# A change to a kernel

A Trainium2 kernel in raw Bass. Each change is traced through the code before it is run; then its result is given, and at the end why.

## The inputs

From the reference program:

~~~python
kernel_name = 'mk_vit_tower_cls_d4_tok_img768_r4_af86bf'
~~~

The reference program's inputs, by name, type and shape:

~~~text
x: float32 [64, 64, 64, 3]
cls_tok: float32 [1, 1, 192]
L0_tok_W: float32 [768, 192]
L0_tok_b: float32 [192]
L0_tok_pos_emb: float32 [16, 192]
L0_attn_qkv_w: float32 [576, 192]
L0_attn_qkv_b: float32 [576]
L0_attn_proj_w: float32 [192, 192]
L0_attn_proj_b: float32 [192]
L0_attn_q_norm_w: float32 [16]
L0_attn_k_norm_w: float32 [16]
L0_ffn_norm1_w: float32 [192]
L0_ffn_w_qkv: float32 [192, 1152]
L0_ffn_w_out: float32 [768, 192]
L0_ffn_norm2_w: float32 [192]
L0_ffn_w_router: float32 [192, 16]
L0_ffn_w_gate_up: float32 [16, 192, 768]
L0_ffn_w_down: float32 [16, 384, 192]
L1_attn_A_real: float32 [192, 64]
L1_attn_A_imag: float32 [192, 64]
L1_attn_B_mat: float32 [192, 64]
L1_attn_C_mat: float32 [192, 64]
L1_attn_log_delta: float32 [192]
L1_ffn_w1: float32 [768, 192]
L1_ffn_b1: float32 [768]
L1_ffn_alpha_w1: float32 [768]
L1_ffn_alpha_a1: float32 [192]
L1_ffn_w2: float32 [192, 768]
L1_ffn_b2: float32 [192]
L1_ffn_alpha_w2: float32 [192]
L1_ffn_alpha_a2: float32 [768]
L2_attn_qkv_w: float32 [576, 192]
L2_attn_qkv_b: float32 [576]
L2_attn_qkv_B: float32 [576, 192]
L2_attn_proj_w: float32 [192, 192]
L2_attn_proj_b: float32 [192]
L2_attn_proj_B: float32 [192, 192]
L2_ffn_moe0_W1: float32 [192, 768]
L2_ffn_moe0_b1: float32 [768]
L2_ffn_moe0_W2: float32 [768, 192]
L2_ffn_moe0_b2: float32 [192]
L2_ffn_A1_W: float32 [5, 192, 768]
L2_ffn_A1_b: float32 [5, 768]
L2_ffn_A2_W: float32 [5, 768, 192]
L2_ffn_A2_b: float32 [5, 192]
L2_ffn_G_W: float32 [6, 192, 2]
L2_ffn_mids: int32 [64]
L3_attn_sp_w: float32 [16, 192]
L3_attn_sp_b: float32 [16]
L3_attn_in_w: float32 [576, 192]
L3_attn_in_b: float32 [576]
L3_attn_out_w: float32 [192, 192]
L3_attn_out_b: float32 [192]
L3_attn_qw: float32 []
L3_ffn_Wg: float32 [192, 4]
L3_ffn_bg: float32 [4]
L3_ffn_W1: float32 [4, 192, 768]
L3_ffn_b1: float32 [4, 768]
L3_ffn_W2: float32 [4, 768, 192]
L3_ffn_b2: float32 [4, 192]
~~~

## The kernel

This version passes the check below. Parts that the changes do not touch are left out, as marked.

~~~python
from contextlib import ExitStack
import numpy as np
import concourse.bass as bass
from concourse import mybir
from concourse.alu_op_type import AluOpType as ALU
F32 = mybir.dt.float32
BF16 = mybir.dt.bfloat16
I32 = mybir.dt.int32
U32 = mybir.dt.uint32
ACT = mybir.ActivationFunctionType
AX_X = mybir.AxisListType.X
B = 64
NP = 16
N = NP + 1
T = B * N
D = 192
# ... lines 17 to 34 left out
KVH = 3
WD = 64
# ... lines 37 to 39 left out
NE = 16
EF = 384
NX = 4
MOE_TILES = (2 * T + NE * 127) // 128
TOP1_TILES = (T + NX * 127) // 128
MASKED = -1e30
class Env:
    def __init__(self, nc, ctx):
        self.nc, self.ctx, self.of_stage, self.of_next = nc, ctx, [], []
    def sb(self, name, shape, dt=F32):
        return self.ctx.enter_context(self.nc.sbuf_tensor(name, shape, dt))
    def keep_sem(self, name):
        return self.ctx.enter_context(self.nc.semaphore(name))
    def sem(self, name):
        self.of_stage.append(self.nc.alloc_semaphore(name))
        return self.of_stage[-1]
# ... lines 56 to 58 left out
    def idle_products(self, n, bank, width=512):
        for _ in range(n):
            self.nc.tensor.matmul(self.ps[bank][:, 0:width], self.ident, self.con[:, 0:width], start=True, stop=True)
# ... lines 62 to 71 left out
    def __init__(self, env, name, x, done, counts, var_banks=(1,) * NC, left=0):
        self.env, self.x, self.done, self.counts, self.var_banks = env, x, done, counts, list(var_banks)
# ... lines 74 to 91 left out
        nc, env = self.env.nc, self.env
# ... lines 93 to 96 left out
        nc, env = self.env.nc, self.env
# ... lines 98 to 101 left out
        nc, env = self.env.nc, self.env
# ... lines 103 to 107 left out
        nc, env = self.env.nc, self.env
# ... lines 109 to 117 left out
        nc, env = self.env.nc, self.env
# ... lines 119 to 125 left out
        nc, env = self.env.nc, self.env
# ... lines 127 to 129 left out
    def overlapped(self, first, second, engine, start, stop=NC, begun=False):
# ... lines 131 to 136 left out
class Weights:
    def __init__(self, env, region, name, dram):
        self.env, self.region, self.name, self.dram = env, region, name, dram
        self.allocate()
    def sb(self, n, shape, dt=F32):
        return self.region.enter_context(self.env.nc.sbuf_tensor(f"{self.name}_{n}", shape, dt))
    def sem(self, n):
        return self.env.keep_sem(f"{self.name}_{n}")
# ... lines 145 to 170 left out
        self.r1, self.r2 = self.sb("r1", [128, NF, D], BF16), self.sb("r2", [HD, 2, FF], BF16)
# ... lines 172 to 196 left out
class RouterWeights(Weights):
    def allocate(self):
        E = self.dram["wr"].shape[2]
# ... lines 200 to 210 left out
        self.E, rows = up.shape[0], up.shape[1]
        self.wu = self.sb("wu", [rows, self.E, 2, up.shape[3]])
        self.wd = self.sb("wd", [128, self.E, down.shape[1] // 128, D])
        self.w_in = [self.sem(f"w{e}_in") for e in range(self.E)]
    def load(self, sp, some=None):
# ... lines 216 to 225 left out
class Response:
    def __init__(self, env, region, dram):
        nc = env.nc
        def sb(n, shape):
            return region.enter_context(nc.sbuf_tensor("response_" + n, shape, F32))
        self.env, self.prm_dram, self.steps = env, dram["prm"], 0
# ... lines 232 to 236 left out
        self.prm_in, self.dve_step, self.act_step, self.pool_step, self.ready = (
            env.keep_sem("response_" + n) for n in ("prm_in", "dve_step", "act_step", "pool_step", "ready"))
# ... lines 239 to 251 left out
        V = nc.vector
# ... lines 253 to 255 left out
        link = self.link
# ... lines 257 to 286 left out
    def link(self, ins):
        self.dve_steps += 1
        ins.then_inc(self.dve_step, 1)
        self.dve.wait_ge(self.dve_step, self.dve_steps)
    def first_taps(self):
        V, link, t, y, prm = self.env.nc.vector, self.link, self.t, self.y, self.prm
# ... lines 293 to 305 left out
        V, link, t, y, tw, sq = self.env.nc.vector, self.link, self.t, self.y, self.tw, self.sq
# ... lines 307 to 316 left out
        V, link, t, tw, sq = self.env.nc.vector, self.link, self.t, self.tw, self.sq
# ... lines 318 to 322 left out
    def on_pool(self, pool, part):
        V, y, z, tw, sq = self.env.nc.gpsimd, self.y, self.z, self.tw, self.sq
# ... lines 325 to 328 left out
        for i, at, n in (((0, 2, 1), (0, 3, 1), (1, 4, 2), (1, 6, 2)), ((2, 8, 4), (2, 12, 4), (3, 16, 1)))[part]:
# ... lines 330 to 334 left out
            step(V.tensor_tensor(y[:, :, at:at + n], y[:, :, at:at + n], z[:, :, 0:n], ALU.subtract))
        if part == 1:
            pool.sem_inc(self.ready, 1)
# ... lines 338 to 340 left out
def stage_tokens(env, patches, w, pos, response, ahead=()):
    nc = env.nc
    with ExitStack() as ctx:
# ... lines 344 to 350 stand in the diff
        eps_ready = env.sem("eps_ready")
        ln = Norm(env, "tok_ln", env.x, placed, [2 * (c + 1) for c in range(NC)], var_banks=(1, 2, 3, 1), left=1)
        block = ctx.enter_context(nc.Block())
        @block.sync
        def _(sp):
            sp.dma_start(ws[:], w).then_inc(w_in, 16)
# ... lines 357 to 368 stand in the diff
            act.dma_start(env.vec[:], env.vec_dram).then_inc(env.vec_in, 16)
            act.dma_start(posb[:], pos).then_inc(pos_in, 16)
            act.dma_start(response.prm[:], response.prm_dram).then_inc(response.prm_in, 16)
            act.dma_start(env.con[:], env.con_dram).then_inc(env.con_in, 16)
            act.wait_ge(env.vec_in, 16)
            c3 = cols(env, "cls")[0:HD, :]
            nc.scalar.activation(env.h4[:, :, :, 0], c3[:, :, None].broadcast_to([HD, 2, B]), ACT.Copy).then_inc(cls_in, 1)
# ... lines 376 to 399 left out
        def _(dve):
# ... lines 401 to 404 left out
            nc.vector.tensor_tensor(posb[:], posb[:], tb[:, :, None].broadcast_to([HD, 2, NP]), ALU.add).then_inc(posb_ready, 1)
            dve.wait_ge(posb_ready, 1)
            for c in range(NC):
                for m in range(2):
                    dve.wait_ge(embedded, 2 * c + m + 1)
                    src = env.ps[2 * c + m][0:HD, 0:IC * NP].rearrange("p (i n) -> p i n", n=NP)
                    nc.vector.tensor_tensor(env.h4[:, m, c * IC:(c + 1) * IC, 1:N], src,
                                            posb[:, m, None, :].broadcast_to([HD, IC, NP]), ALU.add).then_inc(placed, 1)
# ... lines 413 to 427 left out
        def _(pool):
            pool.memset(zero[:], 0.0).then_inc(zero_ready, 1)
# ... lines 430 to 433 left out
def stage_narrow_attention(env, name, weights, rms=False, quantum=False, response=None, ahead=(), before=None, left=0, first_rms=None):
    nc = env.nc
    x, ps = env.x, env.ps
    HP = HN + 1 if quantum else HN
    keys_on_vector = rms or quantum
    with ExitStack() as ctx:
        def sb(n, shape, dt=F32):
            return ctx.enter_context(nc.sbuf_tensor(name + "_" + n, shape, dt))
        def sem(n):
            return env.sem(name + "_" + n)
# ... lines 444 to 483 left out
        pt_ready, pt_evicted, ctx_ready, ct_scaled, ct_turned, ctx_evicted, added = (
            sem(n) for n in ("pt_ready", "pt_evicted", "ctx_ready", "ct_scaled", "ct_turned", "ctx_evicted", "added"))
# ... lines 486 to 1046 left out
    def __init__(self, env, name, src, dst, w, bank, ready_src=None, per_chunk=1, early=False):
        self.bank = env.ps[bank]
        new_sem = env.handed_sem if early else env.sem
        self.env, self.src, self.dst, self.w, self.ready_src, self.per_chunk = env, src, dst, w, ready_src, per_chunk
# ... lines 1051 to 1056 left out
        nc, env = self.env.nc, self.env
# ... lines 1058 to 1063 left out
        nc, env = self.env.nc, self.env
# ... lines 1065 to 1071 left out
        nc, env = self.env.nc, self.env
# ... lines 1073 to 1084 left out
def stage_wide_attention(env, name, weights, n1, before, ahead=()):
    nc = env.nc
    x, x2, ps = env.x, env.x2, env.ps
    JQ = QH // 2
# ... lines 1089 to 1091 left out
    TQK = JQ + KVH
    NT = TQK + 2
    RB = 4
    with ExitStack() as ctx:
        def sb(n, shape, dt=F32):
            return ctx.enter_context(nc.sbuf_tensor(name + "_" + n, shape, dt))
        def sem(n):
            return env.sem(name + "_" + n)
# ... lines 1100 to 1113 left out
        added = sem("added")
        L = NC - 1
        n1.bank, n1.ready_src = ps[0], before.ready
        before.mean_bank = before.var_banks[L] = 1
        n2 = Rms(env, name + "_n2", x, x2, cols(env, "n2w"), 1, added, 2)
        n2.sq, n2.rs = rsq2, rrs2
        zeroed, projected, taken, swapped, sin_done, cos_done, turned = (
            sem(n) for n in ("zeroed", "projected", "taken", "swapped", "sin_done", "cos_done", "turned"))
# ... lines 1122 to 1135 left out
        def _(pe):
            def project(c, t):
# ... lines 1138 to 1147 left out
                if t < TQK:
                    w, at, rows = (wq, 128 * t, 128) if t < JQ else (wk, 128 * (t - JQ), 128)
                else:
                    w, at, rows = (wv, 0, 2 * WD) if t == TQK else (wv, 2 * WD, WD)
# ... lines 1152 to 1329 left out
        def _(pool):
# ... lines 1331 to 1335 left out
            def turn(c):
                for t in range(TQK):
# ... lines 1338 to 1341 left out
                    nc.gpsimd.tensor_tensor(by_token(swp[:, r % RB]), by_token(swp[:, r % RB]), table(env.sin), ALU.mult).then_inc(sin_done, 1)
            turn(0)
            pool.memset(p[:], 0.0).then_inc(zeroed, 1)
            for c in range(NC):
                if c + 1 < NC:
                    turn(c + 1)
                pool.wait_ge(added, 2 * c + 2)
# ... lines 1349 to 1351 left out
        def _(dve):
            def swap(c, t):
                r = TQK * c + t
                dve.wait_ge(taken, NT * c + t + 1)
                nc.vector.stream_shuffle(swp[:, r % RB], raw[:, r % RB], [i ^ 1 for i in range(32)]).then_inc(swapped, 1)
                if c == 0:
                    dve.wait_ge(swapped, r + 1)
                    nc.vector.tensor_tensor(raw[:, r % RB].rearrange("p (i n) -> p i n", n=N),
                                            ps[2 + t % 2][:, 0:CW].rearrange("p (i n) -> p i n", n=N),
                                            env.cos[:, None, :].broadcast_to([128, IC, N]), ALU.mult).then_inc(cos_done, 1)
# ... lines 1362 to 1372 left out
            def shift(g):
# ... lines 1374 to 1377 left out
                nc.vector.tensor_tensor(s[:], sc, env.causal[:, None, None, :].broadcast_to([R, 2, GI, KC]), ALU.add).then_inc(masked, 1)
# ... lines 1379 to 1381 left out
                nc.vector.tensor_tensor(s[:], s[:], mx[:, :, :, None].broadcast_to([R, 2, GI, KC]), ALU.subtract).then_inc(shifted, 1)
# ... lines 1383 to 1403 left out
            dve.wait_ge(zeroed, 2)
            shift(0)
            for c in range(NC):
# ... lines 1407 to 1427 left out
                for m in range(2):
# ... lines 1429 to 1432 left out
                    nc.vector.tensor_tensor(xc, ps[2 + m][0:HD, 0:CW], xc, ALU.add).then_inc(added, 1)
            n2.scale(dve, NC - 1)
            dve.wait_ge(n2.ready, 2 * NC)
def stage_routed_ffn(env, name, router, experts, src, E, K, TL, norm_out, load_experts=False, out=None):
    nc = env.nc
    ps = env.ps
    top2 = K == 2
    RT = 128
    NR = -(-T // RT)
    LAST = T - (NR - 1) * RT
# ... lines 1443 to 1448 left out
    with ExitStack() as ctx:
        def sb(n, shape, dt=F32):
            return ctx.enter_context(nc.sbuf_tensor(name + "_" + n, shape, dt))
        def sem(n):
            return env.sem(name + "_" + n)
        wr, wu, wd = router.wr, experts.wu, experts.wd
        chosen = sb("chosen", [RT, NR, E])
        lg, pr, t1, t2 = (sb(n, [RT, NR, E]) for n in ("lg", "pr", "t1", "t2"))
        picked, place = sb("picked", [RT, K, NR, E]), sb("place", [RT, K, NR, E])
        before = sb("before", [RT, NR + 1, E])
# ... lines 1459 to 1469 stand in the diff
        ys = sb("ys", [RT, 2, D])
        yb = [xtok[:, k, :, 0:D] for k in range(K)]
        if top2:
# ... lines 1473 to 1496 stand in the diff
        def rows(t):
            return LAST if t == NR - 1 else RT
        def wait(eng, s, value):
            if not isinstance(value, int) or value > 0:
                eng.wait_ge(s, value)
# ... lines 1502 to 1511 left out
        def read_back(eng, k):
            for b in range(-(-NR // 2)):
                t, n = 2 * b, min(2, NR - 2 * b)
                at = AT + k * T + t * RT
                if rows(t) == RT:
                    eng.dma_start(yb[k][:, t:t + n], y_rows[at:at + n * RT, :].rearrange("(t p) d -> p t d", p=RT)).then_inc(y_back[b], 16)
                else:
                    eng.dma_start(yb[k][0:LAST, t], y_rows[at:at + LAST, :]).then_inc(y_back[b], 16)
        @block.sync
        def _(sp):
# ... lines 1522 to 1524 left out
            for e in range(min(E, FIRST)):
                sp.wait_ge(w_in[e], 32)
                sp.sem_inc(w_ready, 1)
            if load_experts:
                for p in range(2):
                    sp.wait_ge(x_in[p], 16)
                experts.load(sp, range(FIRST, E))
            for e in range(FIRST, E):
                sp.wait_ge(w_in[e], 32)
                sp.sem_inc(w_ready, 1)
            for p in range(2):
                sp.wait_ge(y_out[p], 16 * (TL // 2))
# ... lines 1537 to 1539 left out
        def _(pe):
            pe.wait_ge(small_in, 16 if top2 else 48)
            for t in range(NR):
                for a in range(2):
                    last = nc.tensor.matmul(ps[7][0:rows(t), t * E:(t + 1) * E], src[:, a, t * RT:t * RT + rows(t)], wr[:, a], start=a == 0, stop=a == 1)
            last.then_inc(routed, 1)
            for t in range(NR):
                for a in range(2):
                    o = (t % 2) * D + a * HD
# ... lines 1549 to 1554 stand in the diff
                for a in range(2):
                    o = (t % 2) * D + a * HD
# ... lines 1557 to 1566 stand in the diff
                for a in range(2):
                    last = nc.tensor.transpose(ps[0][0:HD, a * RT:(a + 1) * RT], xs[:, p, a * HD:(a + 1) * HD], env.ident)
                last.then_inc(x_turned, 1)
            def expert(i):
                return pe.value_load(tile_expert[0:1, bass.ds(i, 1)], min_val=0, max_val=E - 1)
            def up(i, p):
                e = expert(i)
                pe.wait_ge(w_ready, e + 1)
                pe.wait_ge(x_moved, i + 1)
                for u in range(2):
                    if top2:
                        wait(pe, hid_ready if u else acted, i - 1)
                    else:
                        wait(pe, acted, i * 2 + (u - 3))
# ... lines 1581 to 1585 left out
            def turn_hidden(i, p):
                for f in range(HF):
# ... lines 1588 to 1592 left out
                    wait(pe, h_moved, n - 1)
# ... lines 1594 to 1597 left out
            def down(i, p):
                e = expert(i)
                pe.wait_ge(h_moved, i * HF + HF)
                wait(pe, y_moved, i)
# ... lines 1602 to 1605 left out
            def turn_out(t):
                pe.wait_ge(y_back[t // 2], 32)
                if t >= 4:
                    pe.wait_ge(added, t - 3)
                n = rows(t)
                for a in range(2):
                    for k in range(K):
                        last = nc.tensor.matmul(ps[2 + t % 4][0:HD, a * RT:a * RT + n], yb[k][0:n, t, a * HD:(a + 1) * HD], env.ident[0:n, 0:n],
# ... lines 1614 to 1625 stand in the diff
            def body(i, p, ahead):
                if ahead >= 1:
                    up(i + 1, 1 - p)
                turn_hidden(i, p)
                if ahead >= 2:
                    turn_x(i + 2, p)
                if not isinstance(i, int) or i >= 1:
# ... lines 1633 to 1635 left out
            if norm_out:
# ... lines 1637 to 1643 left out
                ln.var(pe, 0)
                turn_out(7)
                turn_out(8)
                ln.var(pe, 1)
# ... lines 1648 to 1678 stand in the diff
                    if top2:
                        wait(act, hid_ready, i - 1)
                        nc.scalar.activation(gs[:, p], ps[2 + 2 * p][:, 0:BW], ACT.Silu).then_inc(acted, 1)
                    else:
                        wait(act, h_turned, i * HF - HF)
                        nc.scalar.activation(hid[:, p, u * BW:(u + 1) * BW], ps[2 + 2 * p + u][:, 0:BW], ACT.Gelu).then_inc(acted, 1)
            def move_hidden(i, p):
                for f in range(HF):
                    act.wait_ge(h_turned, i * HF + (f + 1))
# ... lines 1688 to 1705 stand in the diff
                for p in range(2):
                    act.wait_ge(y_out[p], 16 * (TL // 2))
                read_back(act, 1)
                ln.overlapped(ln.square, ln.rstd, act, 0, 2)
        @block.gpsimd
        def _(pool):
            pool.memset(lg[:], 0.0).then_inc(zeroed, 1)
            if not top2:
                pool.wait_ge(zeroed, 1)
# ... lines 1715 to 1735 stand in the diff
        @block.vector
        def _(dve):
            V = nc.vector
            steps = [0]
            def link(ins):
                steps[0] += 1
                ins.then_inc(chain, 1)
                dve.wait_ge(chain, steps[0])
# ... lines 1744 to 1747 left out
            dve.wait_ge(zeroed, 2)
# ... lines 1749 to 1757 left out
            valid = env.valid[:, :, None].broadcast_to([RT, NR, E])
            if top2:
                V.tensor_tensor(pr[:], lg[:], over(r0), ALU.subtract).then_inc(exp_in, 1)
# ... lines 1761 to 1776 left out
            else:
# ... lines 1778 to 1781 left out
                link(V.tensor_tensor(chosen[:], picked[:, 0], valid, ALU.mult))
            link(V.tensor_copy(t1[:].rearrange("p t e -> p (t e)").rearrange("p (e t) -> p t e", t=NR), chosen[:]))
            link(V.tensor_tensor_scan(flat(t2), env.same_tile[:, 0:NR * E], flat(t1), 0.0, ALU.mult, ALU.add))
            link(V.tensor_copy(before[:, 1:NR + 1], flat(t2).rearrange("p (e t) -> p t e", t=NR)))
            dve.sem_inc(prefix_ready, 1)
            if top2:
                link(V.tensor_copy(share[:], top8[:, :, 0:2].rearrange("p t k -> p k t")))
# ... lines 1789 to 1795 stand in the diff
            link(V.tensor_tensor_scan(cnt[:, 1], env.ones[:, 0:E], cnt[:, 0], 0.0, ALU.mult, ALU.add))
            upto = cnt[:, 1]
            link(V.tensor_tensor(cnt[:, 3], upto, cnt[:, 0], ALU.subtract))
            link(V.tensor_scalar(cnt[:, 3], cnt[:, 3], float(RT), None, ALU.mult))
            link(V.tensor_tensor(lg[:], ps[6][:, 0:NR * E].rearrange("p (t e) -> p t e", e=E), cnt[:, 3:4].broadcast_to([RT, NR, E]), ALU.add))
            for k in range(K):
# ... lines 1802 to 1825 stand in the diff
                wait(dve, h_turned, i - 1)
                V.tensor_tensor(hid[:, p], ps[3 + 2 * p][:, 0:BW], gs[:, p], ALU.mult).then_inc(hid_ready, 1)
# ... lines 1828 to 1848 stand in the diff
            def add(t):
                dve.wait_ge(out_turned, t + 1)
                hc = env.h[:, :, t * RT:t * RT + rows(t)]
                V.tensor_tensor(hc, hc, ps[2 + t % 4][0:HD, 0:2 * RT].rearrange("p (a r) -> p a r", a=2)[:, :, 0:rows(t)], ALU.add)\
                    .then_inc(added, 1)
# ... lines 1854 to 1865 left out
def stage_convolution(env, name, quant, before, ahead=()):
    nc = env.nc
    x, ps = env.x, env.ps
# ... lines 1869 to 1872 left out
    with ExitStack() as ctx:
        def sb(n, shape, dt=F32):
            return ctx.enter_context(nc.sbuf_tensor(name + "_" + n, shape, dt))
        def sem(n):
            return env.sem(name + "_" + n)
        work = [(0, j) for j in range(N)] + [(1, j) for j in range(J1, N)]
        diag = sb("diag", [HD, len(work), HD])
        w1, w2, r1, r2, q1, q2, inverse = quant.w1, quant.w2, quant.r1, quant.r2, quant.q1, quant.q2, quant.inverse
# ... lines 1881 to 1948 left out
        def _(act):
            def make(part):
                for a, j in part:
                    nc.scalar.activation(diag[:, work.index((a, j))], env.ident[0:HD, 0:HD], ACT.Copy, scale=env.taps[:, a, j:j + 1]).then_inc(diag_ready, 1)
            def take_weights(n):
                which, a, f0, count = turns[n]
                act.wait_ge(quant_step, n + 1)
                if which == 0:
                    nc.scalar.activation(q1[:, a, f0 * 128:(f0 + count) * 128], ps[2 + n % 2][0:HD, 0:count * 128], ACT.Copy).then_inc(turned, 1)
                else:
                    nc.scalar.activation(q2[:, f0:f0 + count].rearrange("p f d -> p (f d)"), ps[2 + n % 2][:, 0:count * D], ACT.Copy).then_inc(turned, 1)
# ... lines 1960 to 2008 left out
            def link(ins):
                steps[0] += 1
                ins.then_inc(mean_step, 1)
                dve.wait_ge(mean_step, steps[0])
# ... lines 2013 to 2055 left out
def stage_quantised_ffn(env, name, weights):
    nc = env.nc
    x, ps = env.x, env.ps
    NF = FF // 128
    HALF = NF // 2
    with ExitStack() as ctx:
        def sb(n, shape, dt=F32):
            return ctx.enter_context(nc.sbuf_tensor(name + "_" + n, shape, dt))
        def sem(n):
            return env.sem(name + "_" + n)
# ... lines 2066 to 2072 left out
        up_ready, gelu_ready, down_ready, added = (sem(n) for n in ("up_ready", "gelu_ready", "down_ready", "added"))
# ... lines 2074 to 2151 left out
        def _(dve):
# ... lines 2153 to 2160 left out
            def quant_g(c, half):
                part = slice(half * HALF, (half + 1) * HALF)
# ... lines 2163 to 2196 left out
def stage_class_ffn(env, name, weights, before, ahead=()):
    nc = env.nc
    x, ps = env.x, env.ps
# ... lines 2200 to 2206 left out
    with ExitStack() as ctx:
        def sb(n, shape, dt=F32):
            return ctx.enter_context(nc.sbuf_tensor(name + "_" + n, shape, dt))
        def sem(n):
            return env.sem(name + "_" + n)
# ... lines 2212 to 2225 left out
        before.var_banks[L] = 1
# ... lines 2227 to 2307 left out
        def _(act):
            before.square(act, L)
            before.rstd(act, L)
            for n in range(NU):
                if n == NF:
                    act.wait_ge(gw_in, 16)
                    nc.scalar.activation(gwx[:].rearrange("p a n g d -> p (a n g) d"),
                                         gw[:].rearrange("p a n g -> p (a n g)")[:, :, None].broadcast_to([HD, 4 * NCLS, HD]), ACT.Copy).then_inc(gw_spread, 1)
# ... lines 2316 to 2319 left out
            nc.scalar.activation(z1[:].rearrange("p n b -> p (n b)"), ps[1][0:HD, 0:XW], ACT.Copy).then_inc(z1_moved, 1)
# ... lines 2321 to 2369 left out
ROUND = 1.5 * 2.0 ** 23
# ... lines 2371 to 2376 left out
def tiles(v):
    return np.ascontiguousarray(np.asarray(v).reshape(-1, 128).T)
COLS = {}
def slots(v):
# ... lines 2381 to 2383 left out
def pack_columns(parts):
    out, at = [], 0
# ... lines 2386 to 2394 left out
def constants():
# ... lines 2396 to 2406 left out
    cos = np.tile(np.cos(angle), (2, 1)).astype(np.float32)
    sin = np.tile(np.sin(angle) * np.where(d % 2, 1, -1)[:, None], (2, 1)).astype(np.float32)
    causal = np.full((128, KVH * N), MASKED, np.float32)
    r = np.arange(QH // 2 * N)
    kc = np.arange(KVH * N)
    seen = ((r[:, None] // N) // (QH // KVH // 2) == kc[None] // N) & (kc[None] % N <= r[:, None] % N)
    causal[:len(r)][seen] = 0.0
    ones = np.ones((128, 128), np.float32)
    earlier = np.triu(np.ones((128, 128), np.float32), 1)
# ... lines 2416 to 2421 stand in the diff
    expert_no = np.tile(np.arange(NE, dtype=np.float32), (128, 1))
    same_tile = np.tile((np.arange(NE * NR) % NR != 0).astype(np.float32), (128, 1))
    same_expert = np.tile((np.arange(NX * NR) % NX != 0).astype(np.float32), (128, 1))
# ... lines 2425 to 2431 stand in the diff
    with ctx:
        env = Env(nc, ctx)
        env.h = env.sb("h", [HD, 2, T])
        env.h4 = env.h[:, :, :].rearrange("p a (b n) -> p a b n", n=N)
        env.x = env.sb("x", [HD, 2, T])
        env.x2 = env.sb("x2", [HD, 2, T])
        env.taps = env.sb("taps", [HD, 2, N])
        env.sq = env.sb("ln_sq", [HD, 2, 2, CW])
        env.rs = env.sb("ln_rs", [HD, 2, CW])
        env.ln_eps = env.sb("ln_eps", [128, 1])
        env.rms_eps = env.sb("rms_eps", [128, 1])
        env.vec = env.sb("vec", [128, d["vec"].shape[1]])
        env.vec_dram = d["vec"]
        env.vec_in = env.keep_sem("vec_in")
        env.con = env.sb("con", [128, con_n])
        env.con_dram = d["con"]
        env.con_in = env.keep_sem("con_in")
        def con(name, rows):
            a, n = con_at[name]
            return env.con[0:rows, a:a + n]
# ... lines 2452 to 2464 stand in the diff
        def of(name):
            return {n[len(name) + 1:]: ap for n, ap in d.items() if n.startswith(name + "_")}
        moe_router = RouterWeights(env, ctx, "moe_router", of("moe"))
        with ExitStack() as region:
            env.sq2 = region.enter_context(nc.sbuf_tensor("rms_sq", [HD, 2, 2, CW], F32))
            env.rs2 = region.enter_context(nc.sbuf_tensor("rms_rs", [HD, 2, CW], F32))
# ... lines 2471 to 2480 left out
        with ExitStack() as region:
            experts = ExpertWeights(env, region, "moe", of("moe"))
            last = stage_routed_ffn(env, "moe", moe_router, experts, env.x2, NE, 2, MOE_TILES, norm_out=True, load_experts=True)
            env.end_stage()
        with ExitStack() as region:
# ... lines 2486 to 2498 left out
            with ExitStack() as inner:
                f3_router = RouterWeights(env, inner, "f3_router", of("f3"))
                f3 = ExpertWeights(env, inner, "f3", of("f3"))
# ... lines 2502 to 2505 left out
def prepare(inp):
# ... lines 2507 to 2541 left out
    more = [("s1_ld", halves(g["L1_attn_log_delta"])), ("f1_b1", tiles(g["L1_ffn_b1"])), ("f1_aw1", tiles(g["L1_ffn_alpha_w1"])),
            ("f1_b2", halves(g["L1_ffn_b2"])), ("f1_aw2", halves(g["L1_ffn_alpha_w2"])),
            ("f2_pb1", tiles(g["L2_ffn_moe0_b1"])), ("f2_pb2", halves(g["L2_ffn_moe0_b2"])),
            ("a3_spb", slots(g["L3_attn_sp_b"])), ("a3_spbx", slots(g["L3_attn_sp_b"][swap]))]
# ... lines 2546 to 2556 left out
    at, con_at = 0, {}
# ... lines 2558 to 2574 left out
~~~

## The check

Each version is built for the chip and then run in the instruction-level simulator with its race detector on. The run must end, and the outputs must be finite and agree with the reference within bounds. A version can fail by a data race, a semaphore race, a deadlock, NaN or inf, wrong values, a read of memory that it has not written, or a refusal by the build. The simulator fills memory that was never written with NaN and refuses most reads of bytes that still belong to an earlier tile.

## Change 1, to the kernel above

~~~diff
--- before.py
+++ after.py
@@ -344,7 +344,7 @@
         px = ctx.enter_context(nc.sbuf_tensor("patch_px", [128, NC, KP, IC * NP], F32))
         ws = ctx.enter_context(nc.sbuf_tensor("patch_w", [128, KP, D], F32))
         posb = ctx.enter_context(nc.sbuf_tensor("patch_pos", [HD, 2, NP], F32))
-        zero = ctx.enter_context(nc.sbuf_tensor("slots_zeros", [128, 2 * D + 1], F32))
+        zero = ctx.enter_context(nc.sbuf_tensor("row_zeros", [1, 2 * D], F32))
         w_in, pos_in, zero_ready = env.sem("tok_w_in"), env.sem("tok_pos_in"), env.sem("zero_ready")
         px_in = [env.sem(f"tok_px{c}_in") for c in range(NC)]
         posb_ready, embedded, cls_in, placed = (env.sem("tok_" + n) for n in ("posb_ready", "embedded", "cls_placed", "placed"))
@@ -357,12 +357,11 @@
             for c in range(NC):
                 sp.dma_start(px[:, c], patches[c]).then_inc(px_in[c], 16)
             sp.wait_ge(zero_ready, 1)
-            for slots, tiles, width in ((env.x_slots["moe"], MOE_TILES, D + 2), (env.x_slots["f3"], TOP1_TILES, 2 * D + 1)):
-                sp.dma_start(slots.rearrange("(t p) f -> p t f", p=128), zero[:, None, 0:width].broadcast_to([128, tiles, width]))\
-                    .then_inc(env.slots_zero, 16)
+            for name, width in (("moe", D), ("f3", 2 * D)):
+                sp.dma_start(env.x_rows[name][0:1, :], zero[:, 0:width]).then_inc(env.row_zero, 16)
             for weights in ahead:
                 weights.load(sp)
-            sp.wait_ge(env.slots_zero, 32)
+            sp.wait_ge(env.row_zero, 32)
         @block.scalar
         def _(act):
             act.preload_act_table_set("natural_log_exp_and_others")
@@ -1459,11 +1458,12 @@
         r0, r2 = sb("r0", [RT, NR]), sb("r2", [RT, K, NR])
         cnt = sb("cnt", [RT, 4, E])
         tile_cmp, tile_sum, tile_expert = sb("tile_cmp", [1, TL, E]), sb("tile_sum", [1, TL]), sb("tile_expert", [1, TL], I32)
-        slot = sb("slot", [RT, K, NR], U32)
-        WIDTH = D + 2 if top2 else 2 * D + 1
+        WIDTH = D if top2 else 2 * D
+        LISTS = 2 if top2 else 1
         xtok = sb("xtok", [RT, K, NR, WIDTH])
         xs = sb("xs", [RT, 2, WIDTH])
-        back = sb("back", [RT, TL], U32)
+        back, taken = sb("back", [RT, TL], U32), sb("taken", [RT, TL], U32)
+        number, in_tile, lane = (sb(n, [RT, K, NR]) for n in ("number", "in_tile", "lane"))
         xf = sb("xf", [KU[0], 2, 2, RT])
         hid = sb("hid", [RT, 2, FN])
         hidt = sb("hidt", [128, 2, NH, RT])
@@ -1473,24 +1473,29 @@
             share = sb("share", [RT, 2, NR])
             top8, at8, at = sb("top8", [RT, NR, 8]), sb("at8", [RT, NR, 8], U32), sb("at", [RT, K, NR])
             gs = sb("gs", [RT, 2, BW])
-            part = sb("part", [RT, TL])
+            part, weight = sb("part", [RT, TL]), sb("weight", [RT, K, NR])
+            spare = xtok[:, 1].rearrange("p t d -> p (t d)")
+            listed = spare[:, 0:K * NR * LISTS * TL].rearrange("p (k t l i) -> p k t l i", k=K, t=NR, l=LISTS)
+            here = spare[:, K * NR * LISTS * TL:K * NR * (LISTS + 1) * TL].rearrange("p (k t i) -> p k t i", k=K, t=NR)
+            at_lane = experts.wd[:, E - 4:E].rearrange("p e j d -> p (e j d)").rearrange("p (k t r) -> p k t r", k=K, t=NR)
         else:
             bg, b2 = router.bg, router.b2
             rest = sb("rest", [RT, TL, D])
-        x_slots, y_rows, AT = env.x_slots[name], env.y_rows if top2 else out, TL * RT
+            listed, here, at_lane = sb("listed", [RT, K, NR, LISTS, TL]), sb("here", [RT, K, NR, TL]), sb("at_lane", [RT, K, NR, RT])
+        x_rows, y_rows, AT = env.x_rows[name], env.y_rows if top2 else out, TL * RT
         small_in, w_in = router.small_in, experts.w_in
         routed, exp_in, exp_out, chain = (sem(n) for n in ("routed", "logits_shifted", "logits_exp", "router_steps"))
-        zeroed, prefix_ready, rank_ready, slots_ready, tiles_ready = (
-            sem(n) for n in ("zeroed", "prefix_ready", "rank_ready", "slots_ready", "tiles_ready"))
-        xt_ready, xt_moved, scattered = sem("xt_ready"), sem("xt_moved"), sem("scattered")
+        zeroed, prefix_ready, rank_ready, lanes_ready, tiles_ready = (
+            sem(n) for n in ("zeroed", "prefix_ready", "rank_ready", "lanes_ready", "tiles_ready"))
+        xt_ready, xt_moved, rows_out = sem("xt_ready"), sem("xt_moved"), sem("rows_out")
+        lists_ready, taken_ready = sem("lists_ready"), sem("taken_ready")
         w_ready = sem("w_ready")
         x_in, y_out = [sem("x0_in"), sem("x1_in")], [sem("y0_out"), sem("y1_out")]
         x_turned, x_moved, up_ready, acted, hid_ready, h_turned, h_moved, down_ready, y_moved = (
             sem(n) for n in ("x_turned", "x_moved", "up_ready", "acted", "hid_ready", "hid_turned", "hid_moved", "down_ready", "y_moved"))
         y_back = [sem(f"y{b}_back") for b in range(-(-NR // 2))]
         numbered, row_taken = sem("numbered"), sem("row_taken")
-        shared, out_turned, added = sem("shared"), sem("out_turned"), sem("added")
-        ones_ready, nearly_scattered = sem("ones_ready"), sem("nearly_scattered")
+        out_turned, added, ones_ready = sem("out_turned"), sem("added"), sem("ones_ready")
         ln = Norm(env, name + "_ln", env.x, added, [-(-(c + 1) * CW // RT) for c in range(NC)], var_banks=(1, 6, 7, 1), left=2 if norm_out else 0)
         assert ln.counts == [3, 5, 7, 9] and NR == 9
         block = ctx.enter_context(nc.Block())
@@ -1549,6 +1554,11 @@
                     last = nc.tensor.transpose(ps[1 + t // 2][0:rows(t), o:o + HD], src[:, a, t * RT:t * RT + rows(t)], env.ident[0:HD, 0:HD])
                 if t % 2 or t == NR - 1:
                     last.then_inc(xt_ready, 1)
+            env.idle_products(5 if top2 else 2, 0)
+            pe.wait_ge(prefix_ready, 1)
+            nc.tensor.matmul(ps[6][:, 0:NR * E], env.earlier, chosen[:].rearrange("p t e -> p (t e)"), start=True, stop=False)
+            nc.tensor.matmul(ps[6][:, 0:NR * E], env.ones, before[:, 0:NR].rearrange("p t e -> p (t e)"), start=False, stop=True)
+            nc.tensor.matmul(ps[6][:, NR * E:(NR + 1) * E], env.ones, before[:, NR], start=True, stop=True).then_inc(rank_ready, 1)
             for t in range(0 if top2 else NR):
                 if t % 2 == 0:
                     pe.wait_ge(xt_moved, t // 2 + 1)
@@ -1557,10 +1567,15 @@
                     last = nc.tensor.transpose(ps[1 + t // 2][0:rows(t), o:o + HD], env.h[:, a, t * RT:t * RT + rows(t)], env.ident[0:HD, 0:HD])
                 if t % 2 or t == NR - 1:
                     last.then_inc(xt_ready, 1)
-            pe.wait_ge(prefix_ready, 1)
-            nc.tensor.matmul(ps[6][:, 0:NR * E], env.earlier, chosen[:].rearrange("p t e -> p (t e)"), start=True, stop=False)
-            nc.tensor.matmul(ps[6][:, 0:NR * E], env.ones, before[:, 0:NR].rearrange("p t e -> p (t e)"), start=False, stop=True)
-            nc.tensor.matmul(ps[6][:, NR * E:(NR + 1) * E], env.ones, before[:, NR], start=True, stop=True).then_inc(rank_ready, 1)
+            env.idle_products(3 if top2 else 0, 0)
+            for k in range(K):
+                for t in range(NR):
+                    n = k * NR + t
+                    if n % 3 == 0:
+                        pe.wait_ge(lanes_ready, n // 3 + 1)
+                    last = nc.tensor.matmul(ps[0][:, 2 * RT:2 * RT + LISTS * TL], at_lane[0:rows(t), k, t],
+                                            listed[0:rows(t), k, t].rearrange("p l i -> p (l i)"), start=n == 0, stop=n == K * NR - 1)
+            last.then_inc(lists_ready, 1)
             def turn_x(i, p):
                 pe.wait_ge(x_in[p], i_half(i, p) * 16 + 16)
                 wait(pe, x_moved, i)
@@ -1614,12 +1629,10 @@
                                                 start=k == 0, stop=k == K - 1)
                 last.then_inc(out_turned, 1)
             pe.wait_ge(tiles_ready, 1)
-            pe.wait_ge(xt_moved, 2 * -(-NR // 2))
-            pe.wait_ge(slots_ready, 1)
+            pe.wait_ge(xt_moved, (1 if top2 else 2) * -(-NR // 2))
             if not top2:
                 pe.wait_ge(ones_ready, 1)
-            pe.wait_ge(nearly_scattered, 1)
-            env.idle_products(6, 0)
+            env.idle_products(3, 3)
             turn_x(0, 0)
             turn_x(1, 1)
             up(0, 0)
@@ -1648,31 +1661,38 @@
                 env.idle_products(2, 3)
         @block.scalar
         def _(act):
-            for b in range(-(-NR // 2)):
-                act.wait_ge(xt_ready, b + 1)
+            PAIRS = -(-NR // 2)
+            def move_rows(b, h):
+                act.wait_ge(xt_ready, h * PAIRS + b + 1)
                 n = rows(2 * b)
                 w = min(2, NR - 2 * b)
+                nc.scalar.activation(xtok[0:n, 0, 2 * b:2 * b + w, h * D:(h + 1) * D], ps[1 + b][0:n, 0:w * D].rearrange("p (t d) -> p t d", d=D), ACT.Copy)\
+                    .then_inc(xt_moved, 1)
+            def rows_to_dram(b):
+                act.wait_ge(xt_moved, (0 if top2 else PAIRS) + b + 1)
+                t, w = 2 * b, min(2, NR - 2 * b)
                 for k in range(K):
-                    nc.scalar.activation(xtok[0:n, k, 2 * b:2 * b + w, 0:D], ps[1 + b][0:n, 0:w * D].rearrange("p (t d) -> p t d", d=D), ACT.Copy)\
-                        .then_inc(xt_moved, 1)
-            for b in range(0 if top2 else -(-NR // 2)):
-                act.wait_ge(xt_ready, -(-NR // 2) + b + 1)
-                n = rows(2 * b)
-                w = min(2, NR - 2 * b)
-                nc.scalar.activation(xtok[0:n, 0, 2 * b:2 * b + w, D + 1:], ps[1 + b][0:n, 0:w * D].rearrange("p (t d) -> p t d", d=D), ACT.Copy)\
-                    .then_inc(xt_moved, 1)
+                    at = 1 + k * T + t * RT
+                    if rows(t) == RT:
+                        act.dma_start(x_rows[at:at + w * RT, :].rearrange("(t p) d -> p t d", p=RT), xtok[:, 0, t:t + w]).then_inc(rows_out, 16)
+                    else:
+                        act.dma_start(x_rows[at:at + LAST, :], xtok[0:LAST, 0, t]).then_inc(rows_out, 16)
+            move_rows(0, 0)
             if top2:
                 act.wait_ge(exp_in, 1)
                 nc.scalar.activation(pr[:], pr[:], ACT.Exp).then_inc(exp_out, 1)
-            def load_x(i, p):
-                wait(act, row_taken, i * 2 - 2)
-                act.dma_start(xs[:, p], x_slots[bass.ds(i * RT, RT), :]).then_inc(x_in[p], 16)
-            def move_x(i, p, more):
+            for b in range(1, PAIRS):
+                move_rows(b, 0)
+            if not top2:
+                for b in range(PAIRS):
+                    move_rows(b, 1)
+            act.preload_act_table_set("silu_and_others" if top2 else "gelu_and_others")
+            for b in range(PAIRS):
+                rows_to_dram(b)
+            def move_x(i, p):
                 act.wait_ge(x_turned, i + 1)
                 wait(act, up_ready, i * 2 - 2)
                 nc.scalar.activation(xf[0:HD, p].rearrange("p a r -> p (a r)"), ps[0][0:HD, 0:2 * RT], ACT.Copy).then_inc(x_moved, 1)
-                if more:
-                    load_x(i + 2, p)
             def nonlinear(i, p):
                 for u in range(1 if top2 else 2):
                     act.wait_ge(up_ready, i * 2 + (u + 1))
@@ -1688,18 +1708,15 @@
                     wait(act, down_ready, i - 1)
                     nc.scalar.activation(hidt[:, p, 3 * f:3 * f + 3].rearrange("p j r -> p (j r)"),
                                          ps[(1, 6)[(p * HF + f) % 2]][:, 0:BW], ACT.Copy).then_inc(h_moved, 1)
-            act.wait_ge(scattered, 16 * K * NR)
-            load_x(0, 0)
-            load_x(1, 1)
-            move_x(0, 0, True)
-            move_x(1, 1, True)
+            move_x(0, 0)
+            move_x(1, 1)
             nonlinear(0, 0)
             def body(i, p, ahead):
                 if ahead >= 1:
                     nonlinear(i + 1, 1 - p)
                 move_hidden(i, p)
                 if ahead >= 2:
-                    move_x(i + 2, p, not isinstance(i, int) or i + 4 < TL)
+                    move_x(i + 2, p)
             tiles_loop(act, body)
             if norm_out:
                 act.preload_act_table_set("natural_log_exp_and_others")
@@ -1715,21 +1732,22 @@
                 pool.memset(xf[HD:HD + 1], 1.0).then_inc(ones_ready, 1)
                 pool.wait_ge(ones_ready, 1)
             pool.memset(before[:, 0], 0.0).then_inc(zeroed, 1)
-            pool.tensor_scalar(xtok[:, :, :, D], env.row_no[:, 0:K * NR].rearrange("p (k t) -> p k t", k=K), float(AT), None, ALU.add).then_inc(numbered, 1)
-            pool.wait_ge(env.slots_zero, 32)
-            pool.wait_ge(slots_ready, 1)
-            pool.wait_ge(xt_moved, 2 * -(-NR // 2))
-            pool.wait_ge(numbered, 1)
-            if top2:
-                pool.wait_ge(shared, 1)
-            for t in range(NR):
-                if t == NR - 4 // K:
-                    pool.sem_inc(nearly_scattered, 1)
-                for k in range(K):
-                    nc.gpsimd.indirect_dma_start(x_slots, bass.IndirectOffsetOnAxis(ap=slot[0:rows(t), k, t:t + 1], axis=0),
-                                                 xtok[0:rows(t), k, t], None).then_inc(scattered, 16)
+            pool.tensor_scalar(number[:].rearrange("p k t -> p (k t)"), env.row_no[:, 0:K * NR], float(AT), None, ALU.add).then_inc(numbered, 1)
+            def take_x(i):
+                p = i % 2
+                if i >= 2:
+                    pool.wait_ge(x_turned, i - 1)
+                    if not top2:
+                        pool.wait_ge(row_taken, i - 1)
+                nc.gpsimd.indirect_dma_start(xs[:, p], None, x_rows, bass.IndirectOffsetOnAxis(ap=taken[:, i:i + 1], axis=0)).then_inc(x_in[p], 16)
+            pool.wait_ge(env.row_zero, 32)
+            pool.wait_ge(rows_out, 16 * K * -(-NR // 2))
+            pool.wait_ge(taken_ready, 1)
+            for i in range(5):
+                take_x(i)
             for i in range(TL):
-                pool.wait_ge(row_taken, 2 * i + 2)
+                if i + 5 < TL:
+                    take_x(i + 5)
                 pool.wait_ge(y_moved, i + 1)
                 nc.gpsimd.indirect_dma_start(y_rows, bass.IndirectOffsetOnAxis(ap=back[:, i:i + 1], axis=0), ys[:, i % 2], None)\
                     .then_inc(y_out[i % 2], 16)
@@ -1789,7 +1807,7 @@
                 link(V.tensor_tensor(r0[:], share[:, 0], share[:, 1], ALU.add))
                 link(V.tensor_scalar(r0[:], r0[:], 1e-30, None, ALU.max))
                 link(V.reciprocal(r0[:], r0[:]))
-                V.tensor_tensor(xtok[:, :, :, D + 1], share[:], r0[:, None, :].broadcast_to([RT, 2, NR]), ALU.mult).then_inc(shared, 1)
+                link(V.tensor_tensor(weight[:], share[:], r0[:, None, :].broadcast_to([RT, 2, NR]), ALU.mult))
             dve.wait_ge(rank_ready, 1)
             link(V.tensor_scalar(cnt[:, 0], ps[6][:, NR * E:(NR + 1) * E], 1.0 / RT, (RT - 1.0) / RT - 0.5 + 0.5 / RT, ALU.mult, ALU.add))
             link(V.tensor_scalar(cnt[:, 0], cnt[:, 0], ROUND, ROUND, ALU.add, ALU.subtract))
@@ -1802,24 +1820,41 @@
                 last = V.tensor_tensor(place[:, k], lg[:], picked[:, k], ALU.mult)
             link(last)
             link(V.reduce_sum(r2[:], place[:], AX_X))
-            link(V.tensor_copy(slot[:], r2[:]))
-            dve.sem_inc(slots_ready, 1)
+            link(V.tensor_scalar(in_tile[:], r2[:], 1.0 / RT, 0.5 / RT - 0.5, ALU.mult, ALU.add))
+            link(V.tensor_scalar(in_tile[:], in_tile[:], ROUND, ROUND, ALU.add, ALU.subtract))
+            link(V.scalar_tensor_tensor(lane[:], in_tile[:], -float(RT), r2[:], ALU.mult, ALU.add))
+            dve.wait_ge(numbered, 1)
+            if top2:
+                dve.wait_ge(xt_moved, -(-NR // 2))
+            flat3 = [v.rearrange("p k t -> p (k t)")[:, :, None] for v in (in_tile[:], lane[:], number[:])]
+            here3, lists3 = here[:].rearrange("p k t i -> p (k t) i"), listed[:].rearrange("p k t l i -> p (k t) l i")
+            lanes3 = at_lane[:].rearrange("p k t r -> p (k t) r")
+            over_tiles = [RT, K * NR, TL]
+            link(V.tensor_tensor(here3, env.tile_no[:, None, 0:TL].broadcast_to(over_tiles), flat3[0].broadcast_to(over_tiles), ALU.is_equal))
+            link(V.tensor_tensor(lists3[:, :, 0], here3, flat3[2].broadcast_to(over_tiles), ALU.mult))
+            if top2:
+                link(V.tensor_tensor(lists3[:, :, 1], here3, weight[:].rearrange("p k t -> p (k t)")[:, :, None].broadcast_to(over_tiles), ALU.mult))
+            for g in range(K * NR // 3):
+                V.tensor_tensor(lanes3[:, 3 * g:3 * g + 3], env.lane_no[:, None, :].broadcast_to([RT, 3, RT]),
+                                flat3[1][:, 3 * g:3 * g + 3].broadcast_to([RT, 3, RT]), ALU.is_equal).then_inc(lanes_ready, 1)
             link(V.tensor_tensor(tile_cmp[:], upto[0:1, None, :].broadcast_to([1, TL, E]),
-                                 env.tile_no[:, 0:TL, None].broadcast_to([1, TL, E]), ALU.is_le))
+                                 env.tile_no[0:1, 0:TL, None].broadcast_to([1, TL, E]), ALU.is_le))
             link(V.reduce_sum(tile_sum[:], tile_cmp[:], AX_X))
             link(V.tensor_scalar(tile_expert[:], tile_sum[:], E - 1.0, None, ALU.min))
             dve.sem_inc(tiles_ready, 1)
+            dve.wait_ge(lists_ready, 1)
+            link(V.tensor_scalar(taken[:], ps[0][:, 2 * RT:2 * RT + TL], 1.0 - AT, 0.0, ALU.add, ALU.max))
+            dve.sem_inc(taken_ready, 1)
+            link(V.tensor_tensor(back[:], ps[0][:, 2 * RT:2 * RT + TL], env.slot_no[:, 0:TL], ALU.max))
+            if top2:
+                link(V.tensor_copy(part[:], ps[0][:, 2 * RT + TL:2 * RT + 2 * TL]))
             def expert(i):
                 return dve.value_load(tile_expert[0:1, bass.ds(i, 1)], min_val=0, max_val=E - 1)
             def take_row(i, p):
                 dve.wait_ge(x_in[p], i_half(i, p) * 16 + 16)
-                V.tensor_tensor(back[:, bass.ds(i, 1)], xs[:, p, D:D + 1], env.slot_no[:, bass.ds(i, 1)], ALU.max).then_inc(row_taken, 1)
-                if top2:
-                    V.tensor_copy(part[:, bass.ds(i, 1)], xs[:, p, D + 1:]).then_inc(row_taken, 1)
-                else:
-                    e = expert(i)
-                    V.tensor_tensor(rest[:, bass.ds(i, 1), :].rearrange("p t d -> p (t d)"), xs[:, p, D + 1:],
-                                    b2[:, bass.ds(e, 1), :].rearrange("p e f -> p (e f)"), ALU.add).then_inc(row_taken, 1)
+                e = expert(i)
+                V.tensor_tensor(rest[:, bass.ds(i, 1), :].rearrange("p t d -> p (t d)"), xs[:, p, D:],
+                                b2[:, bass.ds(e, 1), :].rearrange("p e f -> p (e f)"), ALU.add).then_inc(row_taken, 1)
             def gate(i, p):
                 dve.wait_ge(acted, i + 1)
                 dve.wait_ge(up_ready, i * 2 + 2)
@@ -1828,21 +1863,22 @@
             def move_y(i, p):
                 dve.wait_ge(down_ready, i + 1)
                 wait(dve, y_out[p], i_half(i, p) * 16)
-                dve.wait_ge(row_taken, i * 2 + 2)
                 if top2:
                     V.tensor_scalar(ys[:, p], ps[7][:, 0:D], part[:, bass.ds(i, 1)], None, ALU.mult).then_inc(y_moved, 1)
                 else:
+                    dve.wait_ge(row_taken, i + 1)
                     V.tensor_tensor(ys[:, p], ps[7][:, 0:D], rest[:, bass.ds(i, 1), :].rearrange("p t d -> p (t d)"), ALU.add).then_inc(y_moved, 1)
-            take_row(0, 0)
-            take_row(1, 1)
             if top2:
                 gate(0, 0)
+            else:
+                take_row(0, 0)
+                take_row(1, 1)
             def body(i, p, ahead):
                 if top2 and ahead >= 1:
                     gate(i + 1, 1 - p)
                 if not isinstance(i, int) or i >= 1:
                     move_y(i - 1, 1 - p)
-                if ahead >= 2:
+                if not top2 and ahead >= 2:
                     take_row(i + 2, p)
             tiles_loop(dve, body)
             move_y(TL - 1, 1)
@@ -2416,6 +2452,7 @@
     valid = np.ones((128, -(-T // 128)), np.float32)
     valid[T % 128 or 128:, -1] = 0
     tile_no = np.tile(np.arange(MOE_TILES, dtype=np.float32), (128, 1))
+    lane_no = np.tile(np.arange(128, dtype=np.float32), (128, 1))
     NR = -(-T // 128)
     row_no = (np.arange(128)[:, None] + np.arange(2 * NR)[None] % NR * 128 + np.arange(2 * NR)[None] // NR * T).astype(np.float32)
     slot_no = (np.arange(128)[:, None] + 128 * np.arange(MOE_TILES)[None]).astype(np.float32)
@@ -2425,7 +2462,7 @@
     image_mask = (np.arange(128)[:, None] // SLOT == np.arange(4)[None]).astype(np.float32)
     conj = np.where(np.arange(128) % SLOT < QB, 1, -1).astype(np.float32)[:, None]
     slot_sum = ((np.arange(128)[:, None] // SLOT == np.arange(128)[None] // SLOT) & (np.arange(128)[:, None] % SLOT < 2 * QB)).astype(np.float32)
-    return [("earlier", earlier), ("valid", valid), ("tile_no", tile_no), ("row_no", row_no), ("slot_no", slot_no), ("expert_no", expert_no), ("same_tile", same_tile), ("same_expert", same_expert), ("ones", ones), ("image_mask", image_mask), ("conj", conj), ("slot_sum", slot_sum), ("cos", cos), ("sin", sin), ("causal", causal),
+    return [("earlier", earlier), ("valid", valid), ("lane_no", lane_no), ("tile_no", tile_no), ("row_no", row_no), ("slot_no", slot_no), ("expert_no", expert_no), ("same_tile", same_tile), ("same_expert", same_expert), ("ones", ones), ("image_mask", image_mask), ("conj", conj), ("slot_sum", slot_sum), ("cos", cos), ("sin", sin), ("causal", causal),
             ("mean_w", mean_w), ("head_mask", head_mask), ("head_mean", head_mean), ("ident", ident)]
 def build(nc, d, out, con_at, con_n):
     ctx = ExitStack()
@@ -2452,13 +2489,14 @@
         env.mean_w, env.head_mask, env.head_mean, env.ident = con("mean_w", HD), con("head_mask", HD), con("head_mean", HD), con("ident", 128)
         env.ones, env.image_mask, env.conj = con("ones", 128), con("image_mask", 128), con("conj", 128)
         env.slot_sum = con("slot_sum", 128)
-        env.earlier, env.valid, env.tile_no = con("earlier", 128), con("valid", 128), con("tile_no", 1)
+        env.earlier, env.valid, env.tile_no = con("earlier", 128), con("valid", 128), con("tile_no", 128)
         env.row_no, env.slot_no, env.expert_no = con("row_no", 128), con("slot_no", 128), con("expert_no", 128)
+        env.lane_no = con("lane_no", 128)
         env.same_tile, env.same_expert = con("same_tile", 128), con("same_expert", 128)
-        env.x_slots = {"moe": nc.dram_tensor("moe_x_slots", (MOE_TILES * 128, D + 2), F32).ap(),
-                       "f3": nc.dram_tensor("f3_x_slots", (TOP1_TILES * 128, 2 * D + 1), F32).ap()}
+        env.x_rows = {"moe": nc.dram_tensor("moe_x_rows", (1 + 2 * T, D), F32).ap(),
+                      "f3": nc.dram_tensor("f3_x_rows", (1 + T, 2 * D), F32).ap()}
         env.y_rows = nc.dram_tensor("y_rows", (MOE_TILES * 128 + 2 * T, D), F32).ap()
-        env.slots_zero = env.keep_sem("slots_zero")
+        env.row_zero = env.keep_sem("row_zero")
         env.cos, env.sin, env.causal = con("cos", 128), con("sin", 128), con("causal", QH // 2 * N)
         env.psall = ctx.enter_context(nc.psum_tensor("banks", [128, 8, 512], F32))
         env.ps = [env.psall[:, i, :] for i in range(8)]
~~~

### Trace

1. Hunks in order.
   - Tokens: `zero` becomes [1, 384]; two one-row DMAs into `x_rows[...][0:1]`, semaphore `row_zero`.
   - Routed buffers: `slot` goes; `taken`, `number`, `in_tile`, `lane`, `weight` come. `listed`/`here` overlay `xtok[:, 1]` and `at_lane` overlays `experts.wd` (top2).
   - PE: rank products move earlier; list products into `ps[0]` columns from 256; the idle products before `turn_x(0, 0)` change to bank 3.
   - ACT: `move_rows`, `rows_to_dram` (`rows_out`); `load_x` goes.
   - Pool: scatter by slot becomes gather `take_x`.
   - DVE: builds lists, `taken`, `back`, `part`; `take_row` is top1 only.
   - Constants: `lane_no` added, `tile_no` on 128 rows.

2. Shapes. T=1088, NR=9, LAST=64. Top2 has TL=32, E=16, AT=4096; top1 has TL=12, E=4, AT=1536. Does the overlay fit? `spare` has 9*192=1728 columns; `listed` takes 2*9*2*32=1152 and `here` 576, exactly 1728. `at_lane` needs 2*9*128=2304; four experts give 4*3*192=2304. Both fit to the element.

3. Can a weight load destroy `at_lane`? SP waits `x_in[p] >= 16` for both halves before `experts.load(sp, range(FIRST, E))`. `x_in` comes from `take_x`, behind `taken_ready`, behind `lists_ready`, which the last list product increments. So the late loads follow the reads. The value of FIRST is left out; experts 12 to 15 must be in the late part, and no printed line says otherwise.

4. Can `spare` meet another user of `xtok[:, 1]`? `move_rows` writes only `xtok[:, 0]`, and both k DMAs read `xtok[:, 0, ...]`. The next writer is `read_back(act, 1)`, after all `y_out`. By then the lists have been consumed. Disjoint or ordered.

5. Arithmetic. With r2=128a+b, `in_tile` before rounding is a + b/128 + 0.0039 - 0.5, from a-0.496 to a+0.496, so it rounds to a. `lane` is b. The product gives out[lane, i] = the `number` of the row in that slot, or 0. `taken` = max(number+1-AT, 0): AT+r gives 1+r, empty gives 0, the zero row. `rows_to_dram` writes row r at `1 + k * T + t * RT`, matching `row_no` = p+128t+kT. `back` = max(number, slot_no) keeps AT+r for a used slot and the own slot number for an empty one. All integers stay below 2^24, and the matmul operands are F32.

6. Partial tile t=8: `at_lane[0:rows(t), k, t]` and `listed[0:rows(t), ...]` take 64 rows, so invalid tokens do not enter. Unwritten rows of `x_rows` are not named by `taken`. Row 0 is written by `row_zero`, and the pool waits for 32 there.

7. Counts. `lanes_ready` gets K*NR/3 = 6 or 3; PE waits n//3+1, up to 6 or 3. `xt_moved` reaches 5 for top2 and 10 for top1; PE waits `(1 if top2 else 2) * 5`. `rows_out` gets K*5 DMAs and the pool waits 16*K*5. The top1 transposes of `env.h` wait `xt_moved` t//2+1 before reusing banks 1 to 5. All agree.

8. Does the earlier `prefix_ready` wait make a cycle? DVE needs `routed` and, for top2, ACT's Exp. ACT does only `move_rows(0, 0)` first, which needs the first `xt_ready`; PE has issued all those transposes beforehand. No cycle.

9. Does `take_x` deadlock? Take 0 and 1 go freely; 2 waits `x_turned >= 1`, 3 waits 2, 4 waits 3. PE runs `turn_x(0)`, `turn_x(1)`, `up(0, 0)`, then body 0 holds `turn_x(2)`, none of which needs a scatter. Loop trip 0 has `take_x(5)`, waiting 4, so `turn_x(3)` in body 1. Trip i waits for `turn_x(i+3)` in body i+1, whose data were gathered two takes earlier. `move_y(i)` needs scatter i-2, already issued. The last take is i+5=31 at trip 26; later trips only scatter.

10. For top1, `take_x(5)` also waits `row_taken >= 4`, given by `take_row(3)` in DVE body 1 after `move_y(0)`. That move needs `down(0)` and no scatter. The chain advances.

11. Slot reuse of `xs[:, p]`: `take_x(i)` waits `x_turned >= i-1`, which says that transpose i-2 has finished; top1 adds the DVE reader through `row_taken`. One gather per half is in flight at a time, so `x_in[p]` waits have one meaning.

12. Removed waits. The pool used `row_taken` to know that `back` was written. Now `back` and `part` pass through `link` before any `move_y`, and the pool waits `y_moved`. In `move_y`, top1 keeps `row_taken >= i+1`. The `ones_ready` and `tiles_ready` waits of PE remain.

13. Bank 0: DVE reads columns 256 to 319 three times. `taken` is complete before `taken_ready`. The `back` and `part` reads come after it. PE's next products go to bank 3 by `env.idle_products(3, 3)`, whose earlier ACT reads are closed by `xt_moved`. Then `turn_x(0, 0)` writes `ps[0]` columns 0 to 255. Is that ordered with `back` and `part`? Only through `taken_ready`, pool, gather, `x_in[0]`; nothing follows `part`. The bytes are disjoint, but the Trainium skill's PSUM page says that two engines in one bank and quadrant collide at different addresses too.

14. Do they meet in time? After `taken_ready` DVE has two short instructions of at most 32 columns each. PE must sit through an indirect gather on the software path; the Trainium skill's DMA page gives about 2 µs fixed, chiefly the write receipt. The two reads are a few hundred ns each at most. They finish well before the transposes, and no byte is shared. This is unordered by semaphore yet separated in time.

15. Operands: `back` takes one PSUM input and one SBUF input; the pool touches only SBUF and DRAM; gather offsets are U32 as `slot` was. Top2 grows by about 184 bytes plus 512 of constants; top1 by about 5.5 KiB beside four experts instead of sixteen. The full total cannot be formed from the printed lines.

16. Weighing: no certain fault was found. The riskiest new access is the DVE reading of `ps[0]` for `back` and `part` against `turn_x(0, 0)`; disjoint columns and the gather behind `x_in` keep them apart, unless bank sharing is judged by ordering alone. The overlay of `wd` is closed by the `x_in` waits on SP. A pass is forecast, with a bank race as the main alternative.

Verdict before the run: it passes the check (chance of passing: 72 in 100).

### Result

The version failed with a data race.

~~~text
PsumBankConflict: PSUM bank conflict (core 0): PE WRITE(banks) and the earlier DVE READ(banks) both use PSUM bank 0, partitions 0-31, and nothing orders them: the earlier instruction is DVE instruction #390 and engine PE is only synchronized with DVE instructions through #388.
Prior Instruction I-4880 : DVE TensorCopy wait:S[moe_router_steps]>=38 out=[dt.float32@moe_part_set:[[32, 128], [1, 32]]] in=[dt.float32@banks_set+288:[[4096, 128], [1, 32]]]  update:S[moe_router_steps]++1
Current Instruction I-3582 :  PE Matmult wait:S[moe_x0_in]>=16 out=[dt.float32@banks_set:[[4096, 96], [1, 128]]] in=[dt.float32@con_set+1087:[[1215, 128], [1, 128]], dt.float32@moe_xs_set:[[384, 128], [1, 96]]] start_tensor_calc=True stop_tensor_calc=True is_transpose=True tile_size=(128, 128) tile_position=(0, 0) 
~~~

## Trying a fix

Step 13 found this; step 14 wrongly accepted time as order. DVE #390, reading `banks_set+288` (2*128+32), is the `part` copy. The `moe_x0_in` transpose is `turn_x(0, 0)`, covered only through #388. Signalling `taken_ready` after these reads also covers top1's `back`.

~~~diff
--- before.py
+++ after.py
@@ -1845,8 +1845,8 @@
             dve.wait_ge(lists_ready, 1)
             link(V.tensor_scalar(taken[:], ps[0][:, 2 * RT:2 * RT + TL], 1.0 - AT, 0.0, ALU.add, ALU.max))
-            dve.sem_inc(taken_ready, 1)
             link(V.tensor_tensor(back[:], ps[0][:, 2 * RT:2 * RT + TL], env.slot_no[:, 0:TL], ALU.max))
             if top2:
                 link(V.tensor_copy(part[:], ps[0][:, 2 * RT + TL:2 * RT + 2 * TL]))
+            dve.sem_inc(taken_ready, 1)
             def expert(i):
                 return dve.value_load(tile_expert[0:1, bass.ds(i, 1)], min_val=0, max_val=E - 1)
~~~

Each `link` waits for its read, so `taken_ready` now follows the last of these DVE reads of bank 0. Pool, gather and `x_in` carry that order to PE. The reads need only `lists_ready`, so no cycle arises, and no count or space changes. A later fault in the loop or in f3 may still be hidden, which is the main risk; a pass is likely. Chance of passing: 83 in 100.

The patched version passed the check.

The run confirms that the reordered `taken_ready` removes the reported bank race; the patched version was not run on a chip. The patch cures the fault, for top1's `back` read as well, since both reads now finish before any gather can start. It gives up the overlap of the first gathers with those reads: a gather needs `taken` only. No other printed place needed the same mend.

## Why change 1 failed

The rule that decides the case comes from the check's own message: accesses of two engines to one PSUM bank and quadrant must be ordered, even where their bytes differ. The Trainium skill's PSUM page likewise says to guard by bank and quadrant, not by address.

Before the change no such pair stood here. `take_row` built `back` and `part` from `xs` in SBUF, and DVE had no list product to read from `ps[0]`.

On a chip, overlap would raise `PSUM_COLLISION` and spoil reads. Whether the two meet is unsettled: a gather lies between `taken` and the transpose (not run).

The trace in hindsight. Step 14 went wrong. Step 13 had already found the pair, with "nothing follows `part`", the shared bank and the page's warning about different addresses. Step 14 then closed it by duration: the two reads "finish well before the transposes". That took a time gap for an order. The check asks whether anything orders the accesses, and PE's waits before `turn_x(0, 0)` (`tiles_ready`, `xt_moved`, `ones_ready` for top1, `x_in`) named nothing later on DVE than `taken`. Step 16 repeated the error in "disjoint columns and the gather behind `x_in` keep them apart"; it named the bank race as its main alternative, yet still forecast a pass.

Step 13 is also loose in saying that columns 256 to 319 are read three times: for top2 the first two reads take 256 to 287 and `part` takes 288 to 319. The counts of 1728 and 2304 elements and the growth of 184 bytes for top2 recheck.

To carry over. When a semaphore is raised between several reads of one PSUM bank, check that another engine's next access to that bank and quadrant is ordered after the last read, even for other columns; an estimated delay does not supply that order.
